# A change to a kernel

A Trainium2 kernel in raw Bass. Each change is traced through the code before it is run; then its result is given, and at the end why.

## The inputs

From the reference program:

~~~python
kernel_name = 'mk_flamingo_gated_d1_seqx_r4_a57a69'
~~~

The reference program's inputs, by name, type and shape:

~~~text
x: float32 [1, 2048, 256]
ctx_1024: float32 [1, 1601, 256]
mask_1x1xSxS2_bk0: bool [1, 1, 2048, 1601]
g_xattn: float32 [1]
g_ffn: float32 [1]
L0_xattn_Wq: float32 [256, 1024]
L0_xattn_Wk: float32 [256, 1024]
L0_xattn_Wv: float32 [256, 1024]
L0_xattn_Wo: float32 [1024, 256]
L0_ffn_Wg: float32 [8, 256]
L0_ffn_W1: float32 [8, 512, 256]
L0_ffn_W2: float32 [8, 512, 256]
L0_ffn_W3: float32 [8, 256, 512]
~~~

## The kernel

This version passes the check below. Parts that the changes do not touch are left out, as marked.

~~~python
from contextlib import ExitStack
import concourse.bass as bass
from concourse import mybir
F32 = mybir.dt.float32
BF16 = mybir.dt.bfloat16
I32 = mybir.dt.int32
U8 = mybir.dt.uint8
ALU = mybir.AluOpType
ACT = mybir.ActivationFunctionType
AX = mybir.AxisListType
P = 128
S = 2048
SK = 1601
D = 256
H = 16
HD = 64
KT = D // P
NT = S // P
HP = H // 2
GT = 4
GQ = GT * P
NR = NT // GT
CHUNKS = NR * HP
DUOS = CHUNKS * GT
NB = 4
BK = 400
LASTK = SK - (NB - 1) * BK
LAST0 = (NB - 1) * BK
# ... lines 29 to 31 left out
SKP = LAST0 + LASTP
VW = HD + 1
# ... lines 34 to 36 left out
TAIL = LASTK - (NS - 1) * P
RING_P = 8
MASKED = float(2.0 ** 125)
EPS = 1e-5
NE = 8
FH = 512
HT = FH // P
# ... lines 44 to 49 left out
RSQRT_BITS = float(0x5f3759df)
# ... lines 51 to 55 left out
MASK_DMAS = 4
MT = NT // MASK_DMAS
ROUTE0 = HP * GT + 15
LAST_STAGE = 29
BESIDE = ((0, 1, 2, 3), (4, 5, 6, 7), (8, 9, 10), (12, 13, 14), (15, 16), (17, 18, 19, 20, 21), (22, 23), (24, 25), (26, 27), (28, 29))
# ... lines 61 to 68 stand in the diff
LAST_WO = DUOS + 10
STEPS_FAST = DUOS + 12
def block_of(b):
    last = b == NB - 1
    return b * BK, LASTK if last else BK, STRIP if last else BK // NS
def build(nc, x, ctxT, mask, g_xattn, g_ffn, Wq, Wk, Wv, Wo, WgT, W1T, W2T, W3T, out):
    with ExitStack() as ctx:
# ... lines 76 to 79 left out
        def sem(name):
            return ctx.enter_context(nc.semaphore(name))
        xs = sb("xs", [P, NT, D], F32)
        ident = sb("ident", [P, P], F32)
        ones = sb("ones", [P, P], F32)
        before = sb("before", [P, P], F32)
# ... lines 86 to 90 left out
        word_max = sb("word_max", [P, 2, NT], F32)
        rowflag = sb("rowflag", [P, 4], F32)
        plainflag = sb("plainflag", [1, 1], I32)
# ... lines 94 to 108 left out
        both = sb("both", [P, 2 * GT, NE], F32)
# ... lines 110 to 133 left out
        with ExitStack() as attn:
            xnT = sb("xnT", [P, KT, S], F32, attn)
            wq_sb = sb("wq_sb", [P, KT, H * HD], F32, attn)
            with ExitStack() as fast:
                biases = sb("biases", [P, NT, LASTK], BF16, fast)
                kT = sb("kT", [P, HP, LASTK], F32, fast)
                qT = sb("qT", [P, 2, GQ], F32, fast)
                v_sb = sb("v_sb", [P, NS, H, HD], F32, fast)
# ... lines 142 to 147 left out
                with ExitStack() as filling:
                    wv_sb = sb("wv_sb", [P, KT, H * HD], F32, filling)
# ... lines 150 to 153 left out
                wk_sb = sb("wk_sb", [P, KT, H * HD], F32, fast)
                xn = sb("xn", [P, GT, D], F32, fast)
            with ExitStack() as slow:
                g_ctxT = sb("g_ctxT", [P, KT, SKP], F32, slow)
                g_v = sb("g_v", [STRIP, NB * NS, H, VW], F32, slow)
                g_wv = sb("g_wv", [P, KT, H * HD], F32, slow)
                o_rows = sb("o_rows", [P, H * HD], F32, slow)
                g_oT = sb("g_oT", [P, HP, P], F32, slow)
                g_wk = sb("g_wk", [P, KT, H * HD], F32, slow)
# ... lines 163 to 181 left out
            yg = sb("yg", [P, 3, D], F32, ffn)
        ps_s = [psum(f"ps_s{n}") for n in range(4)]
        ps_t = [psum("ps_t0"), psum("ps_t1")]
        ps_o = psum("ps_o")
# ... lines 186 to 195 stand in the diff
        tanh_ready = sem("tanh_ready")
        flag_step, flag_sum, flag_ready = sem("flag_step"), sem("flag_sum"), sem("flag_ready")
        xnT_ps, xnT_ready = sem("xnT_ps"), sem("xnT_ready")
        q_ps, q_ready = sem("q_ps"), sem("q_ready")
        k_ps, k_ready = sem("k_ps"), sem("k_ready")
# ... lines 201 to 245 left out
        def write_pads(eng, e0, e1):
            eng.wait_ge(pads_made, 2)
            eng.wait_ge(pad_rows_ready, 1)
            for e in range(e0, e1):
                row = eng.value_load(pad_row[0:1, e:e + 1], min_val=0, max_val=(NE - 1) * REGION + S)
                eng.dma_start(x_regrouped[bass.ds(row, P), :], pads[:, :]).then_inc(padded, 16)
        def load_expert(eng, e):
            for n, w, k in ((0, W1T, KT), (1, W2T, KT), (2, W3T, HT)):
                eng.dma_start(w_sb[:, e, n * KT * FH:(n + 1) * KT * FH].rearrange("p (k n) -> p k n", k=k),
                              w[e].rearrange("(k p) n -> p k n", p=P)).then_inc(expert_in[e], 16)
        def tiles_there(eng):
            eng.wait_ge(sched_ready, 7)
            return eng.value_load(n_tiles[0:1, 0:1], min_val=FULL, max_val=NG)
        def last_tile(eng):
            return eng.value_load(n_tiles[0:1, 1:2], min_val=FULL - 1, max_val=NG - 1)
        def table(eng, row, s, top_value):
            return eng.value_load(sched[0:1, row, bass.ds(s, 1)], min_val=0, max_val=top_value)
        def scores_bank(u):
            return ps_s[u % 4] if u < 2 * BURST else (ps_s + ps_t)[(u - 2 * BURST) % 5]
# ... lines 265 to 281 stand in the diff
            eng.wait_ge(probs_ready, 2 * PRE)
            eng.wait_ge(inv_ready, PRE - 1)
            eng.wait_ge(scaled, PRE - 1)
            eng.wait_ge(blocks_ready, PRE - 2)
        def q_bank(c):
            return ps_a if c < QUERIES_T else ps_t[1]
        def wo_bank(g, half):
            return ps_s[2 + half] if g == CHUNKS // 2 - 1 else ps_a
        def half_bank(r, half):
            return ps_s[2] if isinstance(r, int) and r == NR - 1 and half == 1 else ps_a
        def last_block_only(eng):
            eng.wait_ge(flag_ready, 1)
            return eng.value_load(plainflag[0:1, 0:1], min_val=0, max_val=1) == 1
# ... lines 295 to 298 left out
        def counts_bank(r):
            return ps_o if isinstance(r, int) and r == NR - 2 else ps_a
        def turned_banks(d):
            return ((ps_s[3], ps_t[1]), (ps_t[0], ps_s[0]), (ps_s[1], ps_s[2]), (ps_s[3], ps_t[1]))[d - LAST_DUO]
        def pv_bank(c):
            return ps_s[0] if c == CHUNKS - 1 else ps_o
        def regroup(eng, c, g, b):
            strips = len(range(g, BLOCKS, 4))
            eng.dma_start(probsT[32 * g:32 * g + 32, c % 2, 0:strips, b, :, :],
# ... lines 308 to 312 left out
        CONSTS = 10
        @block.sync
        def _(sp):
# ... lines 316 to 340 stand in the diff
            sp.dma_start(wg_sb[:, :, :], WgT.rearrange("(k p) e -> p k e", p=P)).then_inc(wg_in, 16)
            def store(g):
                sp.wait_ge(group_added, g + 1)
# ... lines 344 to 379 left out
            with sp.If(last_block_only(sp)):
                sp.wait_ge(pads_set, 2)
                for c in range(CHUNKS - 1):
# ... lines 383 to 385 left out
                    for g in range(4):
                        for b in range(2 if c == CHUNKS - 2 else 3):
# ... lines 388 to 390 left out
                sp.wait_ge(probsT_in[0], 16 * REGROUP * CHUNKS // 2)
                sp.wait_ge(probsT_in[1], 16 * REGROUP * (CHUNKS // 2 - 1))
                sp.wait_ge(q_ready, CHUNKS)
# ... lines 394 to 408 left out
                sp.wait_ge(pv_ready, CHUNKS)
# ... lines 410 to 415 left out
            with sp.Else():
                settled(sp)
                sp.dma_start(g_wk[:, :, :], Wk.rearrange("(k p) n -> p k n", p=P)).then_inc(g_w_in, 16)
# ... lines 419 to 438 left out
            for s in range(FULL, NG):
                sp.wait_ge(xg_in[s % RING], 16 * 5 * (s // RING + 1))
                with sp.If(there > s):
# ... lines 442 to 450 stand in the diff
            pool.memset(v_sb[:, NS - 1, :, :], 0.0).then_inc(pads_ready, 1)
# ... lines 452 to 458 stand in the diff
            pool.affine_select(out=before[:, :], in_=before[:, :], compare_op=ALU.is_gt, fill=0.0, base=0,
                               pattern=[[1, P]], channel_multiplier=-1).then_inc(const_ready, 1)
            for tile, base, step, n in ((rank, NE, -1, NE), (number, 0, 1, NE), (fill, 0, P, NT), (turn, 0, 1, NSCHED)):
                pool.iota(tile[:, :], pattern=[[step, n]], base=base, channel_multiplier=0,
                          allow_small_or_imprecise_dtypes=True).then_inc(const_ready, 1)
            pool.iota(row_no[:, :], pattern=[[P, NT + 1]], base=0, channel_multiplier=1,
                      allow_small_or_imprecise_dtypes=True).then_inc(const_ready, 1)
            def mask_biases(c):
                pool.wait_ge(mask_in[c], 16)
                pool.tensor_scalar(biases[:, c * MT:(c + 1) * MT, :], mask8[:, c * MT:(c + 1) * MT, LAST0:SK],
                                   -MASKED, MASKED, ALU.mult, ALU.add).then_inc(biases_ready, 1)
            pool.wait_ge(pads_made, 1)
            pool.wait_ge(const_ready, CONSTS)
            pool.tensor_copy(pads[:, ID_COL:], row_no[:, NT:]).then_inc(pads_made, 1)
            pool.tensor_scalar(taken[:, :], number[:, :], float(REGION), None, ALU.mult).then_inc(pads_made, 1)
# ... lines 474 to 517 left out
            def scale(d):
                pool.wait_ge(inv_ready, d + 1)
                u = 2 * d % RING_P
                duo = probs[:, u:u + 2, 0:LASTK]
                pool.tensor_tensor(duo, duo, inv_sum[:, u:u + 2].unsqueeze(2).to_broadcast([P, 2, LASTK]), ALU.mult)\
                    .then_inc(scaled, 1)
            def step_of(n):
# ... lines 525 to 531 stand in the diff
                if 1 <= n <= DUOS:
                    scale(n - 1)
                r, s = group_of(n)
                if r is not None:
                    routing(r, s)
            for n in range(PRE):
                step_of(n)
            def fast_attention():
                for n in range(PRE, STEPS_FAST):
                    step_of(n)
                pool.wait_ge(scaled, DUOS)
            def full_attention():
                settled(pool)
                pool.memset(g_ctxT[:, :, SK:], 0.0).then_inc(g_pads, 1)
                pool.memset(g_v[:, :, :, HD:], 1.0).then_inc(g_pads, 1)
# ... lines 547 to 590 left out
        @block.scalar
        def _(act):
            def gates_tanh():
                act.wait_ge(g_in, 32)
# ... lines 595 to 601 stand in the diff
            def move_xnT(c):
                act.wait_ge(xnT_ps, c + 1)
                act.copy(xnT[:, c % 2, c // 2 * GQ:(c // 2 + 1) * GQ], ps_t[c % 2][:, :]).then_inc(xnT_ready, 1)
# ... lines 605 to 611 stand in the diff
                               accum_out=word_max[:, 0, c:c + 1]).then_inc(words_seen, 1)
            def routing(r, s):
                if s in (9, 10):
                    half = s - 9
# ... lines 616 to 627 left out
            def exps(d):
                for u in (2 * d, 2 * d + 1):
                    b = u % RING_P
                    act.wait_ge(masked_ready, u + 1)
                    act.activation(probs[:, b, 0:LASTK], probs[:, b, 0:LASTK], ACT.Exp, bias=neg_max[:, b:b + 1],
                                   scale=-1.0, accum_out=sum_exp[:, b:b + 1]).then_inc(probs_ready, 1)
            def values(c):
# ... lines 635 to 638 left out
                act.copy(v_sb[0:w, s, 8 * half:8 * half + 8, :],
                         ps_o[0:w, :].rearrange("p (h d) -> p h d", h=8)).then_inc(v_ready, 1)
# ... lines 641 to 646 left out
            def move_turned(d):
                act.wait_ge(turned_ps, d - LAST_DUO + 1)
                bank, c, t = turned_banks(d)[1], CHUNKS - 1, d % GT
# ... lines 650 to 653 left out
            def step_of(n):
                if n == PRE:
# ... lines 656 to 658 left out
                if n - 1 in K_STEPS:
                    keys(K_STEPS[n - 1])
# ... lines 661 to 665 left out
                if n % 4 == 1 and 0 <= n // 4 - 3 < CHUNKS:
# ... lines 667 to 670 left out
                r, s = group_of(n)
                if r is not None:
                    routing(r, s)
                if n < DUOS:
# ... lines 675 to 698 stand in the diff
                for n in range(PRE, STEPS_FAST):
                    step_of(n)
                act.wait_ge(probs_ready, 2 * DUOS)
                act.wait_ge(oT_ready, CHUNKS)
            def full_attention():
# ... lines 704 to 710 left out
                for c in range(2 * NB * NS):
                    act.wait_ge(g_v_ps, c + 1)
                    half, w = c % 2, block_of(c // 2 // NS)[2]
                    act.copy(g_v[0:w, c // 2, 8 * half:8 * half + 8, 0:HD],
                             ps_s[half][0:w, :].rearrange("p (h d) -> p h d", h=8)).then_inc(g_v_ready, 1)
                with act.Fori(0, NT) as i:
# ... lines 717 to 720 left out
                    with act.Fori(0, HP) as pair:
                        n = HP * i + pair
                        for b in range(NB):
                            act.wait_ge(g_k_ps, NB * n + b + 1)
                            act.mul(g_k[:, 0:block_of(b)[1]], ps_a[:, 0:block_of(b)[1]], -1.0).then_inc(g_k_ready, 1)
# ... lines 726 to 729 left out
                        for odd in range(2):
                            for b in range(NB):
                                w = block_of(b)[2]
                                act.wait_ge(g_probsT_ps, 2 * NB * n + NB * odd + b + 1)
                                act.copy(g_probsT[0:w, :], ps_t[0][0:w, :]).then_inc(g_probsT_ready, 1)
                    for half in range(2):
                        act.wait_ge(g_oT_ps, 2 * i + half + 1)
                        act.copy(g_oT[:, 4 * half:4 * half + 4, :],
                                 [ps_t[1], ps_a][half][:, :].rearrange("p (c n) -> p c n", c=4)).then_inc(g_oT_ready, 1)
# ... lines 739 to 743 left out
            def experts():
                def silu_of(s):
# ... lines 746 to 748 left out
                    act.activation(silu[:, :], ps_s[0][:, :], ACT.Silu).then_inc(silu_ready, 1)
                def copy_gatedT(s):
# ... lines 751 to 753 left out
                    act.copy(gatedT[:, :, :], ps_t[0][:, :].rearrange("p (k n) -> p k n", k=HT)).then_inc(gatedT_ready, 1)
# ... lines 755 to 781 left out
        def _(dve):
            def rsqrt(n, inv, t, a, values, counter, done):
                if n > 0:
                    dve.wait_ge(counter, done + n)
# ... lines 786 to 800 left out
            def mean_and_rsqrt(t0, t1, done):
# ... lines 802 to 805 left out
                for n in range(11):
                    rsqrt(n, stat[:, 0, t0:t1], stat[:, 1, t0:t1], stat[:, 2, t0:t1], mean_var[:, t0:t1, 1], ln, done)
                dve.wait_ge(ln, done + 11)
# ... lines 809 to 811 left out
                   .then_inc(xn_ready, 1)
            def mask_words(c):
                dve.wait_ge(mask_in[c], 16)
# ... lines 815 to 820 stand in the diff
                normalise(t)
# ... lines 822 to 828 stand in the diff
                dve.tensor_scalar(rowflag[:, 2:3], rowflag[:, 0:1], 0.0, None, ALU.is_equal).then_inc(flag_step, 1)
                dve.tensor_scalar(rowflag[:, 3:4], rowflag[:, 1:2], 0.0, None, ALU.is_gt).then_inc(flag_step, 1)
                dve.wait_ge(flag_step, 4)
                dve.tensor_tensor(rowflag[:, 0:1], rowflag[:, 2:3], rowflag[:, 3:4], ALU.mult).then_inc(flag_step, 1)
            def flag_everywhere():
                dve.wait_ge(flag_sum, 1)
                dve.tensor_scalar(plainflag[:, :], ps_t[1][0:1, 0:1], float(P), None, ALU.is_equal).then_inc(flag_ready, 1)
            def choose_experts(r, n):
                def spread(v):
                    return v.unsqueeze(2).to_broadcast([P, GT, NE])
                ranks = rank[:, :].unsqueeze(1).to_broadcast([P, GT, NE])
                c, n_c = n // 6, n % 6
                if n == 0:
                    dve.wait_ge(logits_ready, r + 1)
                else:
                    dve.wait_ge(chosen_step, 11 * r + n)
                if n_c == 0:
                    ins = dve.tensor_reduce(top[:, c, :], logits[:, :, :], AX.X, ALU.max)
                if n_c == 1:
                    ins = dve.tensor_tensor(won[:, :, :], logits[:, :, :], spread(top[:, c, :]), ALU.is_equal)
                if n_c == 2:
                    ins = dve.tensor_tensor(won[:, :, :], won[:, :, :], ranks, ALU.mult)
                if n_c == 3:
                    ins = dve.tensor_reduce(pick[:, :], won[:, :, :], AX.X, ALU.max)
                if n_c == 4:
                    ins = dve.tensor_tensor(chosen[:, c, :, :], ranks, spread(pick[:, :]), ALU.is_equal)
# ... lines 855 to 912 left out
            def schedule(phase, ops):
# ... lines 914 to 920 left out
                for n in ops:
# ... lines 922 to 962 left out
                    if n == 20:
                        ins = dve.tensor_scalar(n_tiles[:, 1:2], ends[:, NE - 1:], float(N1 - 1), None, ALU.add) if last else \
# ... lines 965 to 970 left out
                    if n == 23:
                        ins = dve.tensor_scalar(used_rows[:, :], used[:, :], float(P), None, ALU.mult)
                    ins.then_inc(route, 1)
                if count - 1 in ops:
                    dve.wait_ge(route, SCHED_OPS * phase + count)
                    dve.tensor_scalar(sched[:, 1, s0:s1], experts_of, float(NE - 1), None, ALU.min).then_inc(sched_ready, 1)
                    dve.tensor_scalar(sched[:, 0, s0:s1], rows_of, float(NOWHERE), None, ALU.min).then_inc(sched_ready, 1)
# ... lines 978 to 984 left out
            def mask_and_max(d):
# ... lines 986 to 988 left out
                for u in (2 * d, 2 * d + 1):
# ... lines 990 to 993 left out
                    dve.tensor_tensor_reduce(probs[:, b, 0:LASTK], scores_bank(u)[:, 0:LASTK], biases[:, tile, :],
                                             HD ** -0.5, 3e38, ALU.add, ALU.min, neg_max[:, b:b + 1])\
# ... lines 996 to 1009 left out
            def move_turned(d):
                dve.wait_ge(turned_ps, d - LAST_DUO + 1)
                bank, c, t = turned_banks(d)[0], CHUNKS - 1, d % GT
# ... lines 1013 to 1016 left out
            def residual(g, half):
                t0 = GT * (g // 4) + 2 * half
                dve.wait_ge(wo_ps, 2 * g + half + 1)
                if g == CHUNKS // 2 - 1:
# ... lines 1021 to 1028 left out
            def step_of(n):
                if n == PRE - 1:
                    flag_everywhere()
                if PRE <= n < PRE + 4:
                    statistics(GT + 3 * (n - PRE), GT + 3 * (n - PRE) + 3)
                if n == PRE + 4:
                    mean_and_rsqrt(GT, NT, 11)
                if PRE + 5 <= n < PRE + 11:
                    for t in (2 * (n - PRE - 5), 2 * (n - PRE - 5) + 1):
# ... lines 1038 to 1043 left out
                    residual((n - 19) // 8, 0)
                if n % 8 == 7 and n >= 23:
                    residual((n - 23) // 8, 1)
                if n == LAST_WO + 1:
# ... lines 1048 to 1055 stand in the diff
                if r is not None:
                    routing(r, s)
                if n == PRE - 3:
                    mask_flag()
# ... lines 1060 to 1064 left out
                if n in (129, 131):
                    if n == 129:
                        dve.wait_ge(pv_ready, CHUNKS - 2)
# ... lines 1068 to 1072 left out
            for n in range(PRE):
                step_of(n)
            def fast_attention():
                for n in range(PRE, STEPS_FAST):
                    step_of(n)
            def full_attention():
# ... lines 1079 to 1087 left out
                with dve.Fori(0, NT) as i:
# ... lines 1089 to 1094 left out
                    with dve.Fori(0, HP) as pair:
# ... lines 1096 to 1099 left out
                        for b in range(NB):
                            k0, keys, _ = block_of(b)
                            for odd in range(2):
                                dve.wait_ge(g_scores_ready, 2 * NB * n + 2 * b + odd + 1)
                                dve.sem_inc(carried, 1)
                                dve.tensor_tensor_reduce(g_probs[:, odd, k0:k0 + keys], ps_s[odd][:, 0:keys],
                                                         g_bias[:, k0:k0 + keys], HD ** -0.5, 3e38, ALU.add, ALU.min,
                                                         g_min[:, odd, b:b + 1]).then_inc(g_masked_ready, 1)
                        dve.wait_ge(g_masked_ready, 2 * NB * n + 2 * NB + 2)
                        for odd in range(2):
                            dve.tensor_reduce(g_min[:, odd, 4:5], g_min[:, odd, 0:NB], AX.X, ALU.min).then_inc(g_min_ready, 1)
                        for odd in range(2):
                            dve.wait_ge(g_pv_block, 2 * NB * n + NB * odd + NB + 1)
                            dve.reciprocal(g_min[:, odd, 5:6], ps_o[:, HD:VW]).then_inc(g_inv_ready, 1)
                            dve.wait_ge(g_inv_ready, 2 * n + odd + 1)
                            dve.tensor_scalar(o_rows[:, bass.ds(pair * P + odd * HD, HD)], ps_o[:, 0:HD],
                                              g_min[:, odd, 5:6], None, ALU.mult).then_inc(g_o_ready, 1)
                    dve.wait_ge(g_wo_ps, i + 1)
                    dve.scalar_tensor_tensor(out=xs[:, i, :], in0=ps_s[2][:, 0:D], scalar=tanh_g[:, 0:1],
# ... lines 1119 to 1130 left out
            def experts():
                def gate(s):
# ... lines 1133 to 1136 left out
                    dve.tensor_tensor(gated[:, :], ps_s[1][:, :], silu[:, :], ALU.mult).then_inc(gated_ready, 1)
                def weigh(s, slot, buf):
# ... lines 1139 to 1145 left out
                    dve.tensor_scalar(yg[:, buf, :], ps_o[:, 0:D], mine[:, W_COL - D:W_COL - D + 1], None, ALU.mult)\
# ... lines 1147 to 1175 left out
                fast_attention()
                experts()
            with dve.Else():
                full_attention()
# ... lines 1180 to 1192 stand in the diff
                i, p = c // HP, c % HP
                for k in range(KT):
                    mm = pe.matmul(q_bank(c)[:, :], wq_sb[:, k, p * P:(p + 1) * P], xnT[:, k, i * GQ:(i + 1) * GQ],
                                   start=(k == 0), stop=(k == KT - 1))
                mm.then_inc(q_ps, 1)
            def transpose_xn(c):
# ... lines 1199 to 1202 left out
                for t in range(GT):
                    tile = xn[:, t, :] if c < 2 else xn_late[:, t0 - GT + t, :]
                    mm = pe.transpose(ps_t[c % 2][:, t * P:(t + 1) * P], tile[:, k * P:(k + 1) * P], ident[:, :])
                mm.then_inc(xnT_ps, 1)
            def routing(r, s):
                if s in (8, 9):
# ... lines 1209 to 1213 left out
                    for t in range(2):
                        for k in range(KT):
                            mm = pe.transpose(half_bank(r, half)[:, (KT * t + k) * P:(KT * t + k + 1) * P],
                                              rows[:, 0, 2 * half + t, k * P:(k + 1) * P], ident[:, :])
                    mm.then_inc(rowsT_ps, 1)
                if s == 12:
                    pe.wait_ge(wg_in, 16)
                    pe.wait_ge(rowsT_ready, 2 * r + 2)
                    for t in range(GT):
                        for k in range(KT):
                            mm = pe.matmul(ps_a[:, t * NE:(t + 1) * NE], rowsT[:, t, k, :], wg_sb[:, k, :],
                                           start=(k == 0), stop=(k == KT - 1))
                    mm.then_inc(logits_ps, 1)
                if s == 17:
                    pe.wait_ge(both_ready, 3 * r + 3)
                    if counts_bank(r) is ps_o:
                        pe.wait_ge(oT_ready, CHUNKS - 2)
                    else:
                        pe.wait_ge(logits_ready, r + 1)
                    pe.matmul(counts_bank(r)[:, 0:CN * NE], ones[:, :], counts[:, :, :].rearrange("p t e -> p (t e)"),
                              start=True, stop=False)
                    pe.matmul(counts_bank(r)[:, 0:GT * NE], before[:, :], both[:, GT:, :].rearrange("p t e -> p (t e)"),
                              start=False, stop=True).then_inc(counts_ps, 1)
            def scores(d):
                c, t = d // GT, d % GT
# ... lines 1239 to 1245 stand in the diff
                    pe.wait_ge(masked_ready, 2 * d - (3 if d >= BURST + 2 else 2))
                for k0, k1 in ((0, 201), (201, LASTK)):
                    for odd in range(2):
                        h0 = odd * HD
                        mm = pe.matmul(scores_bank(2 * d + odd)[:, k0:k1], qT[h0:h0 + HD, c % 2, t * P:(t + 1) * P],
                                       kT[h0:h0 + HD, c % HP, k0:k1], start=True, stop=True)
                        if k0:
                            mm.then_inc(scores_ready, 1)
            def values(c):
                s, half = c // 2, c % 2
                w = TAIL if s == NS - 1 else P
                if c == 0:
                    pe.wait_ge(wv_in, 16)
                else:
                    pe.wait_ge(v_ready, c)
                for k in range(KT):
                    mm = pe.matmul(ps_o[0:w, :], ctx_last[:, k, s * P:s * P + w],
                                   wv_sb[:, k, half * 512:(half + 1) * 512], start=(k == 0), stop=(k == KT - 1))
                mm.then_inc(v_ps, 1)
            def turn(d):
                pe.wait_ge(scaled, d + 1)
                pe.wait_ge(masked_ready, min(2 * d + 4, 2 * DUOS))
                pe.wait_ge(q_ready, CHUNKS)
# ... lines 1269 to 1271 left out
                for odd in range(2):
                    for s in range(NS):
                        w = min(P, PW - s * P)
                        mm = pe.transpose(turned_banks(d)[odd][0:w, s * P:(s + 1) * P],
                                          probs[:, (2 * d + odd) % RING_P, s * P:s * P + w], ident[:, :])
                mm.then_inc(turned_ps, 1)
            def probs_v(c, part):
                if part == 0:
# ... lines 1280 to 1282 left out
                    if c == CHUNKS - 1:
                        pe.wait_ge(turned[0], 2 * GT)
                        pe.wait_ge(turned[1], 2 * GT)
                    else:
# ... lines 1287 to 1289 left out
                        if c == CHUNKS - 2:
                            pe.wait_ge(counts_ready, NR - 1)
                for s in (2 * part, 2 * part + 1):
                    for odd in range(2):
                        mm = pe.matmul(pv_bank(c)[odd * HD:(odd + 1) * HD, :], v_sb[:, s, 2 * (c % HP) + odd, :],
                                       probsT[:, c % 2, s, :, odd, :], start=(s == 0), stop=(s == NS - 1))
                if part == 1:
                    mm.then_inc(pv_ready, 1)
            def out_projection(g, half):
                pe.wait_ge(oT_ready, 2 * g + 2)
                for n in range(2):
                    t = 2 * half + n
                    for c in (2 * g, 2 * g + 1):
                        mm = pe.matmul(wo_bank(g, half)[:, n * D:(n + 1) * D], oT[:, c % 4, t * P:(t + 1) * P], wo_sb[:, c % HP, :],
                                       start=(c == 2 * g), stop=(c == 2 * g + 1))
                mm.then_inc(wo_ps, 1)
            def halves_before(n):
                return max(0, min(CHUNKS, (n - 15) // 4))
            def step_of(n):
                if n == PRE - 1:
                    pe.wait_ge(flag_step, 5)
                    pe.matmul(ps_t[1][0:1, 0:1], ones[:, 0:1], rowflag[:, 0:1], start=True, stop=True).then_inc(flag_sum, 1)
                r, s = group_of(n)
                if n < BURST:
                    scores(n)
                elif n % 2 == 0 and n < DUOS:
                    scores(n)
                    scores(n + 1)
                if 2 <= n < 2 + 2 * NS:
                    values(n - 2)
                if n in K_STEPS:
                    if K_STEPS[n] == 4:
                        pe.wait_ge(wk1_in, 16)
                    keys(K_STEPS[n])
                if XN_STEP <= n < XN_STEP + 3:
                    if n == XN_STEP:
                        pe.wait_ge(k_ready, HP)
# ... lines 1327 to 1337 left out
                if n % 4 == 1:
                    if n // 4 + 1 == 4:
                        pe.wait_ge(w_in[1], 16)
                    if n // 4 + 1 < QUERIES_T:
                        queries(n // 4 + 1)
                if n % 4 == 2 and 0 <= (n - 18) // 4 < CHUNKS:
                    if n < 4 * QUERIES_T:
                        pe.wait_ge(q_ready, min(n // 4 + 2, QUERIES_T))
# ... lines 1346 to 1352 left out
                if n % 4 == 3 and QUERIES_T <= n // 4 + 2 < CHUNKS:
# ... lines 1354 to 1356 left out
                    pe.wait_ge(q_ready, c)
                    queries(c)
                if n % 4 == 0 and 0 <= (n - 12) // 4 < CHUNKS - 1:
# ... lines 1360 to 1364 left out
                if n == 133:
                    probs_v(CHUNKS - 1, 0)
                    probs_v(CHUNKS - 1, 1)
                if s in (8, 9, 12, 17):
# ... lines 1369 to 1380 stand in the diff
                for n in range(PRE, STEPS_FAST):
                    step_of(n)
                pe.wait_ge(x2_ready, CHUNKS - 2)
            def full_attention():
# ... lines 1385 to 1387 left out
                pe.wait_ge(q_ready, 1)
# ... lines 1389 to 1392 left out
                for c in range(2 * NB * NS):
# ... lines 1394 to 1396 left out
                    for k in range(KT):
                        mm = pe.matmul(ps_s[half][0:w, :], g_ctxT[:, k, k0 + s * w:k0 + (s + 1) * w],
                                       g_wv[:, k, half * 512:(half + 1) * 512], start=(k == 0), stop=(k == KT - 1))
                    mm.then_inc(g_v_ps, 1)
                pe.wait_ge(g_v_ready, 2 * NB * NS)
                with pe.Fori(0, NT) as i:
                    pe.wait_ge(g_x2_ready, i + 1)
                    for half in range(2):
                        pe.wait_ge(g_q_ready, 2 * i + half + 1)
                        for pair in range(4):
                            for k in range(KT):
                                mm = pe.matmul(ps_a[:, pair * P:(pair + 1) * P],
                                               wq_sb[:, k, (4 * half + pair) * P:(4 * half + pair + 1) * P],
                                               xnT[:, k, bass.ts(i, P)], start=(k == 0), stop=(k == KT - 1))
                        mm.then_inc(g_q_ps, 1)
                    pe.wait_ge(g_q_ready, 2 * i + 3)
                    pe.sem_inc(carried, 1)
                    with pe.Fori(0, HP) as pair:
                        n = HP * i + pair
                        pe.wait_ge(g_staged, 2 * n + 2)
                        for b in range(NB):
                            k0, keys, _ = block_of(b)
                            pe.wait_ge(g_k_ready, NB * n + b + 1)
                            for k in range(KT):
                                mm = pe.matmul(ps_a[:, 0:keys], g_wk_pair[:, k, :], g_ctxT[:, k, k0:k0 + keys],
                                               start=(k == 0), stop=(k == KT - 1))
                            mm.then_inc(g_k_ps, 1)
                            pe.wait_ge(g_k_ready, NB * n + b + 2)
                            for odd in range(2):
                                pe.wait_ge(g_masked_ready, 2 * NB * n + 2 * b + odd + 1)
                                pe.matmul(ps_s[odd][:, 0:keys], g_q[odd * HD:(odd + 1) * HD, :],
                                          g_k[odd * HD:(odd + 1) * HD, 0:keys], start=True, stop=True)\
                                  .then_inc(g_scores_ready, 1)
                        for odd in range(2):
                            pe.wait_ge(g_probs_ready, 2 * n + odd + 1)
                            pe.wait_ge(g_o_ready, 2 * n + odd + 1)
                            for b in range(NB):
                                k0, _, w = block_of(b)
                                pe.wait_ge(g_probsT_ready, 2 * NB * n + NB * odd + b + 1)
                                for s in range(NS):
                                    mm = pe.transpose(ps_t[0][0:w, s * P:(s + 1) * P],
                                                      g_probs[:, odd, k0 + s * w:k0 + (s + 1) * w], ident[:, :])
                                mm.then_inc(g_probsT_ps, 1)
                                pe.wait_ge(g_probsT_ready, 2 * NB * n + NB * odd + b + 2)
                                for s in range(NS):
                                    mm = pe.matmul(ps_o[:, 0:VW], g_probsT[0:w, s * P:(s + 1) * P],
                                                   g_v[0:w, b * NS + s, bass.ds(2 * pair + odd, 1), :].squeeze(1),
                                                   start=(b == 0 and s == 0), stop=(b == NB - 1 and s == NS - 1))
                                mm.then_inc(g_pv_block, 1)
                    pe.wait_ge(g_o_ready, H * i + H + 1)
                    for half in range(2):
                        for p in range(4):
                            mm = pe.transpose([ps_t[1], ps_a][half][:, p * P:(p + 1) * P],
                                              o_rows[:, (4 * half + p) * P:(4 * half + p + 1) * P], ident[:, :])
                        mm.then_inc(g_oT_ps, 1)
                    pe.wait_ge(g_oT_ready, 2 * i + 2)
                    for p in range(HP):
                        mm = pe.matmul(ps_s[2][:, 0:D], g_oT[:, p, :], wo_sb[:, p, :], start=(p == 0), stop=(p == HP - 1))
                    mm.then_inc(g_wo_ps, 1)
# ... lines 1456 to 1461 left out
            def experts():
                def hidden(s, buf, expert, n, bank, done):
                    for k in range(KT):
                        mm = pe.matmul(bank[:, :], xgT[:, buf, k, :],
                                       w_sb[:, bass.ds(expert, 1), (n * KT + k) * FH:(n * KT + k + 1) * FH].squeeze(1),
                                       start=(k == 0), stop=(k == KT - 1))
                    mm.then_inc(done, 1)
# ... lines 1469 to 1478 left out
                def transpose_gated(s):
                    pe.wait_ge(gated_ready, s + 1)
                    pe.wait_ge(gatedT_ready, s + 1)
                    for k in range(HT):
                        mm = pe.transpose(ps_t[0][:, k * P:(k + 1) * P], gated[:, k * P:(k + 1) * P], ident[:, :])
                    mm.then_inc(gatedT_ps, 1)
                def project_down(s, expert):
                    pe.wait_ge(gatedT_ready, s + 2)
                    pe.wait_ge(y_ready, s + 1)
                    for k in range(HT):
                        mm = pe.matmul(ps_o[:, 0:D], gatedT[:, k, :], w_sb[:, bass.ds(expert, 1), 2 * KT * FH + k * D:2 * KT * FH + (k + 1) * D].squeeze(1), start=(k == 0), stop=(k == HT - 1))
                    mm.then_inc(y_ps, 1)
# ... lines 1491 to 1562 left out
~~~

## The check

Each version is built for the chip and then run in the instruction-level simulator with its race detector on. The run must end, and the outputs must be finite and agree with the reference within bounds. A version can fail by a data race, a semaphore race, a deadlock, NaN or inf, wrong values, a read of memory that it has not written, or a refusal by the build. The simulator fills memory that was never written with NaN and refuses most reads of bytes that still belong to an earlier tile. The race detector takes semaphore waits and drains, with what follows from them, as order. Queue order serves between TensorE's matmuls and transposes, except in the row-tile case below; on another engine it does not order a compute instruction's write after an earlier compute instruction's read, whatever the distance. It also counts as data races, when nothing orders them, two engines on one PSUM bank and 32-partition quadrant, reads included; two matmuls from different row tiles of one tiling mode into one bank and quadrant; and two Pool instructions in which different Q7 cores both read or both write the same 16 partitions, the cores being counted from each operand's start partition. A wait on an engine's compute instruction covers its earlier compute instructions. Most reads of SBUF or PSUM bytes last written under another tensor's name are refused, padding included.

## Change 1, to the kernel above

~~~diff
--- before.py
+++ after.py
@@ -61,8 +61,12 @@
 SCHED_TILES = {2: (1, range(0, 12)), 3: (1, range(12, 24)), 7: (2, range(0, 11)), 8: (2, range(11, 22))}
 SCHED_STEP = 103
 LAST_DUO = DUOS - GT
-PRE = 6
-K_STEPS = {0: 2, 6: 3, 7: 4, 8: 5, 10: 6, 12: 7}
+WARM = 16
+WORDS_DVE = (1,)
+WORDS_ACT = {1: 2, 4: 3}
+WORDS_LAST = {0: 1, 1: 2, 3: 3}
+PRE = 8
+K_STEPS = {6: 3, 7: 4, 8: 5, 10: 6, 12: 7}
 BURST = 24
 QUERIES_T = HP
 XN_STEP = 20
@@ -186,10 +190,10 @@
         ps_a = psum("ps_a")
         x_in, w_in, g_in = [sem(f"x{g}_in") for g in range(NR)], [sem("w0_in"), sem("w1_in")], sem("g_in")
         wo_in = sem("wo_in")
-        kv_in, wk1_in, wv_in = sem("kv_in"), sem("wk1_in"), sem("wv_in")
+        kv_in, wk0_in, wk1_in, wv_in = sem("kv_in"), sem("wk0_in"), sem("wk1_in"), sem("wv_in")
         mask_in = [sem(f"mask{c}_in") for c in range(MASK_DMAS)]
         mask_pad, biases_ready = sem("mask_pad"), sem("biases_ready")
-        words_seen, mask_seen = sem("words_seen"), sem("mask_seen")
+        words_seen, words_of, mask_seen = sem("words_seen"), sem("words_of"), sem("mask_seen")
         const_ready, pads_ready = sem("const_ready"), sem("pads_ready")
         ln_stat, ln = sem("ln_stat"), sem("ln")
         std_ready, xn_ready = sem("std_ready"), sem("xn_ready")
@@ -265,17 +269,19 @@
         def settled(eng):
             eng.wait_ge(w_in[0], 16)
             eng.wait_ge(w_in[1], 16)
+            eng.wait_ge(wk0_in, 16)
             eng.wait_ge(wk1_in, 16)
             eng.wait_ge(wo_in, 16)
             eng.wait_ge(wv_in, 16)
             eng.wait_ge(g_in, 32)
             eng.wait_ge(pads_set, 2)
-            eng.wait_ge(k_ready, 3)
+            eng.wait_ge(k_ready, 4)
             eng.wait_ge(xnT_ready, 2)
             eng.wait_ge(biases_ready, MASK_DMAS)
-            eng.wait_ge(words_seen, MASK_DMAS)
+            eng.wait_ge(words_seen, MASK_DMAS - len(WORDS_DVE))
+            eng.wait_ge(words_of, len(WORDS_DVE))
             eng.wait_ge(mask_seen, MASK_DMAS)
-            eng.wait_ge(q_ready, 2)
+            eng.wait_ge(q_ready, 3)
             eng.wait_ge(v_ps, PRE - 2)
             eng.wait_ge(v_ready, PRE - 3)
             eng.wait_ge(masked_ready, 2 * PRE)
@@ -316,25 +322,26 @@
             def load_x(g):
                 sp.dma_start(xs[:, GT * g:GT * g + GT, :], x[g * GQ:(g + 1) * GQ, :].rearrange("(t p) d -> p t d", p=P))\
                   .then_inc(x_in[g], 16)
-            def load_half(w_tile, w, half, done):
-                c0, c1 = half * H * HD // 2, (half + 1) * H * HD // 2
+            def load_part(w_tile, w, c0, c1, done):
+                c0, c1 = c0 * P, c1 * P
                 sp.dma_start(w_tile[:, :, c0:c1], w[:, c0:c1].rearrange("(k p) n -> p k n", p=P)).then_inc(done, 16)
             def load_mask(c):
                 sp.dma_start(mask8[:, c * MT:(c + 1) * MT, 0:SK], mask[c * MT * P:(c + 1) * MT * P, :]
                              .rearrange("(t p) k -> p t k", p=P)).then_inc(mask_in[c], 16)
             load_x(0)
             sp.dma_start(ctx_last[:, :, 0:LASTK], ctxT[:, LAST0:].rearrange("(k p) n -> p k n", p=P)).then_inc(kv_in, 16)
-            load_half(wk_sb, Wk, 0, kv_in)
-            load_half(wq_sb, Wq, 0, w_in[0])
+            load_part(wk_sb, Wk, 0, 2, kv_in)
+            load_part(wq_sb, Wq, 0, 4, w_in[0])
+            load_part(wk_sb, Wk, 2, 4, wk0_in)
             sp.wait_ge(mask_pad, 1)
             load_mask(0)
             sp.dma_start(wv_sb[:, :, :], Wv.rearrange("(k p) n -> p k n", p=P)).then_inc(wv_in, 16)
             for c in range(1, MASK_DMAS):
                 load_mask(c)
-            load_half(wk_sb, Wk, 1, wk1_in)
+            load_part(wk_sb, Wk, 4, 8, wk1_in)
             for g in range(1, NR):
                 load_x(g)
-            load_half(wq_sb, Wq, 1, w_in[1])
+            load_part(wq_sb, Wq, 4, 8, w_in[1])
             sp.dma_start(gates[:, 0:1], g_xattn.partition_broadcast(P)).then_inc(g_in, 16)
             sp.dma_start(gates[:, 1:2], g_ffn.partition_broadcast(P)).then_inc(g_in, 16)
             sp.dma_start(wo_sb[:, :, :], Wo.rearrange("(k p) n -> p k n", p=P)).then_inc(wo_in, 16)
@@ -442,9 +449,10 @@
                     sp.wait_ge(added, 16 * (s + 1))
         @block.gpsimd
         def _(pool):
+            pool.memset(ones[:, :], 1.0).then_inc(const_ready, 1)
             pool.memset(mask8[:, :, SKP - 4:], 0).then_inc(mask_pad, 1)
             pool.memset(ident[:, :], 0.0).then_inc(const_ready, 1)
-            pool.wait_ge(const_ready, 1)
+            pool.wait_ge(const_ready, 2)
             pool.affine_select(out=ident[:, :], in_=ident[:, :], compare_op=ALU.not_equal, fill=1.0, base=0,
                                pattern=[[-1, P]], channel_multiplier=1).then_inc(const_ready, 1)
             pool.memset(probs[:, :, LASTK:], 0.0).then_inc(pads_set, 1)
@@ -452,7 +460,6 @@
             pool.memset(both[:, 0:GT, :], 0.0).then_inc(pads_ready, 1)
             pool.memset(used[:, :], 0.0).then_inc(pads_ready, 1)
             pool.memset(used_rows[:, :], 0.0).then_inc(pads_ready, 1)
-            pool.memset(ones[:, :], 1.0).then_inc(const_ready, 1)
             pool.memset(pads[:, :], 0.0).then_inc(pads_made, 1)
             pool.memset(before[:, :], 1.0).then_inc(const_ready, 1)
             pool.wait_ge(const_ready, 4)
@@ -525,7 +532,8 @@
                 if n < MASK_DMAS:
                     mask_biases(n)
                 if n == PRE - 1:
-                    pool.wait_ge(words_seen, MASK_DMAS)
+                    pool.wait_ge(words_seen, MASK_DMAS - len(WORDS_DVE))
+                    pool.wait_ge(words_of, len(WORDS_DVE))
                     pool.wait_ge(mask_seen, MASK_DMAS)
                     pool.wait_ge(biases_ready, MASK_DMAS)
                     pool.memset(probsT[:, :, NS - 1, :, :, :], 0.0).then_inc(pads_set, 1)
@@ -595,7 +603,7 @@
                 act.activation(tanh_g[:, :], gates[:, :], ACT.Tanh).then_inc(tanh_ready, 1)
             def keys(p):
                 act.wait_ge(k_ps, p + 1)
-                act.mul(kT[:, p, :], (ps_s[p] if p < 2 else ps_t[p % 2])[:, 0:LASTK], -1.0).then_inc(k_ready, 1)
+                act.mul(kT[:, p, :], (ps_s[2 + p] if p < 2 else ps_t[p % 2])[:, 0:LASTK], -1.0).then_inc(k_ready, 1)
             def queries(c):
                 act.wait_ge(q_ps, c + 1)
                 act.copy(qT[:, c % 2, :], q_bank(c)[:, :]).then_inc(q_ready, 1)
@@ -605,7 +613,7 @@
             def mask_words(c):
                 act.wait_ge(mask_in[c], 16)
                 if c >= 1:
-                    act.wait_ge(words_seen, c)
+                    act.wait_ge(words_seen, len([b for b in range(c) if b not in WORDS_DVE]))
                 words = mask8[:, c * MT:(c + 1) * MT, :].bitcast(I32)
                 act.activation(blocksT[:, 1, 0:5, :, :].rearrange("p c u n -> p (c u n)")[:, 0:MT * LAST0 // 4]
                                .rearrange("p (t n) -> p t n", t=MT), words[:, :, 0:LAST0 // 4], ACT.Copy,
@@ -675,24 +683,25 @@
                     exps(n)
                 if n % 4 == 0 and QUERIES_T < n // 4 + 2 <= CHUNKS:
                     queries(n // 4 + 1)
-                if n + 1 < MASK_DMAS:
-                    mask_words(n + 1)
-                if n % 4 in (2, 3) and 0 <= (n - 6) // 4 < CHUNKS - 1:
+                if n in WORDS_ACT:
+                    mask_words(WORDS_ACT[n])
+                if n % 4 in (2, 3) and 1 <= (n - 6) // 4 < CHUNKS - 1 or n in (PRE, PRE + 1):
                     c = (n - 6) // 4
-                    if n == 6:
+                    if n == PRE:
                         act.wait_ge(pads_set, 2)
                     act.wait_ge(blocks_ready, GT * (c + 1))
                     if c >= 2:
                         act.wait_ge(pv_ready, c - 1)
-                    for g in (0, 1) if n % 4 == 2 else (2, 3):
+                    for g in (0, 1) if n % 2 == 0 else (2, 3):
                         for b in (2, 3) if c == CHUNKS - 2 else (3,):
                             regroup(act, c, g, b)
             keys(0)
-            keys(1)
             move_xnT(0)
             move_xnT(1)
+            keys(1)
+            mask_words(0)
             queries(0)
-            mask_words(0)
+            keys(2)
             for n in range(PRE):
                 step_of(n)
             def fast_attention():
@@ -815,6 +824,9 @@
                 words = mask8[:, c * MT:(c + 1) * MT, :].bitcast(I32)
                 dve.tensor_reduce(word_max[:, 1, c * MT:(c + 1) * MT], words[:, :, LAST0 // 4:], AX.X, ALU.max)\
                    .then_inc(mask_seen, 1)
+                if c in WORDS_DVE:
+                    dve.tensor_reduce(word_max[:, 0, c:c + 1], words[:, :, 0:LAST0 // 4], AX.XY, ALU.max)\
+                       .then_inc(words_of, 1)
             statistics(0, GT)
             mean_and_rsqrt(0, GT, 0)
             for t in range(GT):
@@ -822,7 +834,8 @@
             mask_words(0)
             def mask_flag():
                 dve.wait_ge(mask_seen, MASK_DMAS)
-                dve.wait_ge(words_seen, MASK_DMAS)
+                dve.wait_ge(words_seen, MASK_DMAS - len(WORDS_DVE))
+                dve.wait_ge(words_of, len(WORDS_DVE))
                 dve.tensor_reduce(rowflag[:, 0:1], word_max[:, 0, 0:MASK_DMAS], AX.X, ALU.max).then_inc(flag_step, 1)
                 dve.tensor_reduce(rowflag[:, 1:2], word_max[:, 1, :], AX.X, ALU.min).then_inc(flag_step, 1)
                 dve.wait_ge(flag_step, 2)
@@ -1048,8 +1061,8 @@
                     residual(CHUNKS // 2 - 1, 1)
                 if n < DUOS:
                     mask_and_max(n)
-                if n + 1 < MASK_DMAS:
-                    mask_words(n + 1)
+                if n in WORDS_LAST:
+                    mask_words(WORDS_LAST[n])
                 if 2 <= n < LAST_DUO + 2:
                     transpose_blocks(n - 2)
                 r, s = group_of(n)
@@ -1180,13 +1193,16 @@
                 experts()
         @block.tensor
         def _(pe):
+            pe.wait_ge(const_ready, 1)
+            for n in range(WARM):
+                pe.matmul(ps_o[:, 0:P], ones[:, :], ones[:, :], start=True, stop=True)
             pe.wait_ge(const_ready, CONSTS)
             pe.wait_ge(kv_in, CTX_WK)
             def keys(p):
                 if p >= 4:
                     pe.wait_ge(k_ready, p - 1)
                 for k in range(KT):
-                    mm = pe.matmul((ps_s[p] if p < 2 else ps_t[p % 2])[:, 0:LASTK], wk_sb[:, k, p * P:(p + 1) * P],
+                    mm = pe.matmul((ps_s[2 + p] if p < 2 else ps_t[p % 2])[:, 0:LASTK], wk_sb[:, k, p * P:(p + 1) * P],
                                    ctx_last[:, k, 0:LASTK], start=(k == 0), stop=(k == KT - 1))
                 mm.then_inc(k_ps, 1)
             def queries(c):
@@ -1239,7 +1255,9 @@
                 if t == 0:
                     pe.wait_ge(q_ready, c + 1)
                     if c < HP:
-                        pe.wait_ge(k_ready, max(2, c + 1))
+                        pe.wait_ge(k_ready, c + 1)
+                if d == 1:
+                    pe.wait_ge(k_ready, 2)
                 if d == BURST + 2:
                     pe.wait_ge(xnT_ready, 2 * NR)
                 if d >= 2:
@@ -1369,12 +1387,14 @@
                     pe.wait_ge(x2_ready, halves_before(n))
                     routing(r, s)
             keys(0)
-            keys(1)
             transpose_xn(0)
             transpose_xn(1)
+            keys(1)
             pe.wait_ge(w_in[0], 16)
             pe.wait_ge(xnT_ready, 2)
             queries(0)
+            pe.wait_ge(wk0_in, 16)
+            keys(2)
             for n in range(PRE):
                 step_of(n)
             def fast_attention():
~~~

### Trace

1. The hunks in order:
 - Constants: `WARM`, `WORDS_DVE`, `WORDS_ACT` and `WORDS_LAST` are new. `PRE` goes from 6 to 8, and entry `0: 2` leaves `K_STEPS`.
 - Semaphores `wk0_in` and `words_of` are added.
 - `settled`: new counts for `k_ready`, `q_ready`, `words_seen` and `words_of`, and a wait on `wk0_in`.
 - Sync: `load_part` splits `wk_sb` into pairs 0-1 (`kv_in`), 2-3 (`wk0_in`) and 4-7 (`wk1_in`).
 - Pool: the memset of `ones` moves to the front, the first `const_ready` wait becomes 2, and the `PRE - 1` waits change.
 - Scalar: `keys` reads `ps_s[2 + p]` for p < 2. `mask_words`, the first regroups and the prologue order change.
 - Vector: a reduction into `word_max[:, 0, 1]`, the flag waits, and the schedule `WORDS_LAST`.
 - Tensor: 16 warm matmuls into `ps_o`, `keys` banks moved, `scores` waits changed, prologue reordered with `keys(2)` in it.

2. Constants on Pool. The increments are now `ones` 1, `ident` memset 2, `affine_select` 3, `before` 4. The later `pool.wait_ge(const_ready, 4)` therefore still covers the memset of `before`. One more select, four iotas and `row_no` make 10, equal to `CONSTS = 10`. All increments come from Pool, and a wait covers an engine's earlier instructions, so value 1 means `ones` is written.

3. Warm matmuls. Is `ones` read before it is written? `pe.wait_ge(const_ready, 1)` closes that. The output `ps_o[:, 0:P]` is 128 fp32 columns in one bank, and the operands are fp32 in SBUF. The next user shown is `values(0)` at n = 2 with `start=(k == 0)`, on the same engine. Scalar first reads `ps_o` for a value copy. No engine meets the warm writes.

4. Weight parts. Parts 0-2, 2-4 and 4-8 times 128 columns cover 0-255, 256-511 and 512-1023. `keys(0)` and `keys(1)` follow `kv_in`, `keys(2)` and `keys(3)` follow `pe.wait_ge(wk0_in, 16)`, and `keys(4)` follows `wk1_in`. `CTX_WK` is defined in a left-out line, but `kv_in` still receives two DMAs. The `wq_sb` halves are unchanged.

5. Prologue banks. Tensor: `keys(0)` in `ps_s[2]`, transposes in `ps_t[0]` and `ps_t[1]`, `keys(1)` in `ps_s[3]`, `queries(0)` in `ps_a`, `keys(2)` in `ps_t[0]`. Before `keys(2)` overwrites `ps_t[0]`, `pe.wait_ge(xnT_ready, 2)` covers Scalar's move out of it. Scalar takes `keys(0)`, the moves, `keys(1)`, `mask_words(0)`, `queries(0)`, `keys(2)`, the same relative order, so no cycle appears. `scores(0)` writes `ps_s[0]` and `ps_s[1]`, untouched by keys. `scores(1)` writes `ps_s[2]` and `ps_s[3]`, guarded by the new `pe.wait_ge(k_ready, 2)`. For d = 4, 8 and 12 the wait is 2, 3 and 4, as kT pairs 1, 2 and 3 need.

6. Mask words. Scalar runs c = 0, 2, 3; its waits on `words_seen` are 1 for c = 2 and 2 for c = 3, matching its own increments. Vector does c = 1, so the totals are 3 and 1, as `settled` expects. Could Scalar's scratch in `blocksT[:, 1]` at step 4 meet Vector's `transpose_blocks(4)` at step 6? `mask_flag` at step `PRE - 3` = 5 waits for `words_seen` 3 before that, so it closes. Column 1 of `word_max[:, 0, :]` is written by Vector, and `dve.wait_ge(words_of, len(WORDS_DVE))` orders its read.

7. Regroups. The Scalar condition gives n = 8 and 9 for chunk 0, both with c = 0, then n = 10 and 11 for c = 1. The strip pairs are (0, 1) at even n and (2, 3) at odd n. The wait on `pads_set` moves to n = 8, after Pool's memset at step 7.

8. What does `PRE = 8` move into the prefix? `for n in range(PRE)` now runs n = 0 to 7, and `K_STEPS` holds `6: 3, 7: 4`. So `keys(3)` and `keys(4)` run before the branch on the flag. The flag matmul sits at n = 7 and writes `ps_t[1][0:1, 0:1]`. `keys(3)` writes `ps_t[3 % 2]`, which is `ps_t[1]`. Formerly the flag matmul was at n = 5, and `keys(3)` at n = 6 lay beyond the branch. Do the two uses now collide?

9. The Tensor order is fixed by the printed lines. At n = 6 it issues `scores(6)`, `values(4)` and then `keys(3)`, whose last matmul brings `k_ps` to 4. At n = 7 the first lines are `pe.wait_ge(flag_step, 5)` and `pe.matmul(ps_t[1][0:1, 0:1], ...)`. `keys(3)` has no wait for p < 4, and no wait on `k_ready` 4 stands between it and the flag matmul.

10. Scalar empties `keys(3)` in its own step 7: `if n - 1 in K_STEPS` gives `K_STEPS[6]` = 3. It waits for `k_ps` 4 and reads `ps_t[1][:, 0:LASTK]`, LASTK = 401. Could `flag_step` 5 imply that this read is done? Vector increments it in `mask_flag` at its step 5, after the mask words and scores of d = 5. Scalar's step 7 comes after `exps(6)` in step 6, which waits for `masked_ready` 14, produced by Vector's step 6. So `flag_step` 5 comes before Scalar's read can be reached, and cannot depend on it.

11. The flag matmul and Scalar's read of element [0, 0] are therefore unordered, and both touch quadrant 0 of bank `ps_t[1]`. The matmul's `flag_sum` is awaited only by Vector. Vector's `flag_everywhere` at step 7 also reads `ps_t[1][0:1, 0:1]`, and nothing shown orders that with Scalar's 401-column read. The Trainium skill's PSUM page says two engines on one bank and quadrant at once collide, reads against reads included. If the matmul lands first, `kT[0, 3, 0]` also takes minus the flag sum in place of a key value.

12. Remaining places. `keys(4)` at n = 7 uses `ps_t[0]` and waits for `k_ready` 3, which covers `keys(2)`. `queries(2)` in Scalar's step 6 explains `q_ready` 3 in `settled`, and `keys(3)` in Scalar's step 7 explains `k_ready` 4. No wait found so far lacks its increment, so nothing holds the run back from reaching n = 7.

13. The fault in steps 9 to 11 lies in the prefix that every run executes, on either side of the flag. It is an unordered write over a pending read in PSUM, with a bank conflict beside it. The wrong key element would be a later consequence. The forecast is a data race on `ps_t[1]`.

Verdict before the run: it fails with a data race (chance of passing: 4 in 100).

### Result

The version failed with a data race.

~~~text
PsumBankConflict: PSUM bank conflict (core 0): Activation READ(ps_t1) and the earlier PE WRITE(ps_t1) both use PSUM bank 5, partitions 0-31, and nothing orders them: the earlier instruction is PE instruction #77 and engine Activation is only synchronized with PE instructions through #76.
Prior Instruction I-10181 :  PE Matmult wait:S[flag_step]>=5 out=[dt.float32@ps_t1_set:[[512, 1], [1, 1]]] in=[dt.float32@rowflag_set:[[4, 128], [1, 1]], dt.float32@ones_set:[[128, 128], [1, 1]]] start_tensor_calc=True stop_tensor_calc=True tile_size=(128, 32) tile_position=(0, 0)  update:S[flag_sum]++1
Current Instruction I-4735 : ACT Activation wait:S[k_ps]>=4 out=[dt.float32@kT_set+1203:[[3208, 128], [1, 401]]] in=[dt.float32@ps_t1_set:[[512, 128], [1, 401]], 0, -1, 0] func=ActivationFunctionType.Identity  update:S[k_ready]++1
~~~

## Trying a fix

Steps 9 to 11 found this: PE #77 is the flag matmul on `ps_t[1]`, and Activation's `k_ps` 4 read covers only #76. It needs `k_ready` 4. Step 8's `keys(4)`, read from `wk_sb` inside the prefix, likewise escapes `settled`; that needs `k_ps` 5.

~~~diff
--- before.py
+++ after.py
@@ -277,4 +277,5 @@
             eng.wait_ge(pads_set, 2)
             eng.wait_ge(k_ready, 4)
+            eng.wait_ge(k_ps, 5)
             eng.wait_ge(xnT_ready, 2)
             eng.wait_ge(biases_ready, MASK_DMAS)
@@ -1327,4 +1328,5 @@
                 if n == PRE - 1:
                     pe.wait_ge(flag_step, 5)
+                    pe.wait_ge(k_ready, 4)
                     pe.matmul(ps_t[1][0:1, 0:1], ones[:, 0:1], rowflag[:, 0:1], start=True, stop=True).then_inc(flag_sum, 1)
                 r, s = group_of(n)
~~~

`k_ready` 4 puts Scalar's copy before the flag matmul and, through `flag_sum`, before Vector's read. Scalar reaches that copy after `masked_ready` 14, which Vector's step 6 supplies without the flag, so no cycle forms. `keys(5)` comes after the branch on `flag_ready`. The wait on `k_ps` 5 is met by the five key products of the prefix. The remaining risk is a fault in left-out lines that depend on `PRE`. Chance of passing: 85 in 100.

The patched version passed the check.

The run confirms that `k_ready` 4 before the flag matmul closes the reported pair; the patched version was not run on a chip. The patch cures the fault. It gives up letting the flag matmul and PE's work behind it overlap Scalar's copy of `keys(3)`. Moving `keys(3)` and its successors in `K_STEPS` behind the branch would be another place, which was not run. `settled` would then have to wait for `k_ready` 3 and drop the wait on `k_ps` 5, since the full path would reach neither 4 nor 5. No run tested alone the `k_ps` 5 wait in `settled`, so it is not proven.

## Why change 1 failed

The rule is the check's own: two engines on one PSUM bank and quadrant need an order between them that follows from waits or drains, reads included. With `PRE = 6` the flag matmul stood at step 5, before `keys(3)` at step 6, so Scalar's read, which waits for `keys(3)`, was ordered after the flag matmul.

On a chip (not run) the PSUM page gives `PSUM_COLLISION` and wrong data when such accesses coincide; if the matmul lands first, one key element is replaced. So the hazard is real, depending on timing.

The trace in hindsight. The cause was reached as reported, and steps 8 to 11 decided it.

The count in step 12 holds on the code: Scalar's `queries(n // 4 + 1)` gives `queries(1)` at n = 2 and `queries(2)` at n = 6, so with `queries(0)` the total is 3. That step explained the new counts in `settled`, but did not ask which wait there covers `keys(4)`; the patched version adds one.

Step 4 leaned on `CTX_WK`, whose line is left out, and step 3 on the printed `ps_o` users alone. The second conflict named in step 11, Vector's flag read against Scalar's read, is not in the message; in the patched version `k_ready` 4, followed by `flag_sum`, orders that pair too.

To carry over. When a change shifts a step across others that use its PSUM bank, list every user of that bank in the new order. For each two users on different engines that share a quadrant, reads included, find the waits or drains that order them, directly or through other engines.
